# A change to a kernel

A Trainium2 kernel in Tile for eight cores. Each change is traced through the code before it is run; then its result is given, and at the end why.

## The inputs

From the reference program:

~~~python
kernel_name = 'mk_recurrent_d1_jaxref_r2_92911a'
~~~

The reference program's inputs, by name, type and shape, before any split over the cores:

~~~text
L0_attn_x: bfloat16 [4, 1024, 1024]
L0_attn_Wq: bfloat16 [1024, 1024]
L0_attn_Wk: bfloat16 [256, 1024]
L0_attn_Wv: bfloat16 [256, 1024]
L0_attn_Wo: bfloat16 [1024, 1024]
L0_ffn_in_gamma: bfloat16 [1024]
L0_ffn_in_beta: bfloat16 [1024]
L0_ffn_agg_w: bfloat16 [1024, 1024]
L0_ffn_agg_b: bfloat16 [1024]
L0_ffn_pn_gamma: bfloat16 [1024]
L0_ffn_pn_beta: bfloat16 [1024]
L0_ffn_d1_w: bfloat16 [1024, 4096]
L0_ffn_d1_b: bfloat16 [4096]
L0_ffn_d2_w: bfloat16 [4096, 1024]
L0_ffn_d2_b: bfloat16 [1024]
L0_ffn_bc_w: bfloat16 [1024, 1024]
L0_ffn_bc_b: bfloat16 [1024]
L0_ffn_gate_w: bfloat16 [1024, 1024]
L0_ffn_gate_b: bfloat16 [1024]
L0_ffn_out_gamma: bfloat16 [1024]
L0_ffn_out_beta: bfloat16 [1024]
~~~

## The kernel

This version passes the check below.

~~~python
import numpy as np
import concourse.bass as bass
import concourse.tile as tile
from concourse import bass_isa, mybir
from concourse.masks import make_identity
from concourse.libnrt import (
    PhysicalAddress,
    get_dma_mask_from_physical,
    logical_to_physical_core_id,
)
F32 = mybir.dt.float32
BF16 = mybir.dt.bfloat16
AF = mybir.ActivationFunctionType
OP = mybir.AluOpType
AX = mybir.AxisListType
RED = bass_isa.ReduceOp
ENG = mybir.EngineType
ALL8 = ("core_a", "core_b", "hbm")
GROUPS = [list(range(8))]
def input_shard_spec():
    return {
        "L0_attn_x": (("core_a", "core_b"), None, None),
        "L0_attn_Wq": ("hbm", None),
        "L0_attn_Wk": ("hbm", None),
        "L0_attn_Wv": ("hbm", None),
        "L0_attn_Wo": ("hbm", None),
        "L0_ffn_agg_w": (None, "hbm"),
        "L0_ffn_agg_b": ("hbm",),
        "L0_ffn_d1_w": (None, ALL8),
        "L0_ffn_d1_b": (ALL8,),
        "L0_ffn_d2_w": (ALL8, None),
        "L0_ffn_bc_w": (None, "hbm"),
        "L0_ffn_bc_b": ("hbm",),
        "L0_ffn_gate_w": (None, "hbm"),
        "L0_ffn_gate_b": ("hbm",),
        "L0_ffn_out_gamma": ("hbm",),
        "L0_ffn_out_beta": ("hbm",),
    }
def route(arm, rank):
    lg = arm.logical
    dst = logical_to_physical_core_id(lg - lg % 8 + rank, arm.node_id_4, trn_type="TRN2")
    pa = PhysicalAddress.from_phys(dst)
    return pa, get_dma_mask_from_physical(arm.pa.phys, dst)
def bits(mask):
    return bin(mask).count("1")
def pick(mask, n):
    out, got = 0, 0
    for e in range(16):
        if mask >> e & 1 and got < n:
            out |= 1 << e
            got += 1
    return out
def kernel(tc, ins, outs):
    nc = tc.nc
    out = outs[0]
    i = {k.replace("L0_attn_", "").replace("L0_ffn_", ""): v for k, v in ins.items()}
    i = {k: v[:] for k, v in i.items()}
    x = i["x"]
    x = x.rearrange("b t c -> (b t) c")
    V, S, G, T, SP = nc.vector, nc.scalar, nc.gpsimd, nc.tensor, nc.sync
    eye = nc.inline_tensor(
        np.repeat(np.repeat(np.eye(4, dtype=np.float32), 2, axis=0)[:, None, :], 128, axis=1), name="eye4"
    )
    gat = nc.dram_tensor("gat", [4, 1024, 1024], BF16)
    from contextlib import ExitStack
    with ExitStack() as es:
        pool = lambda name, bufs=1: es.enter_context(tc.sbuf_pool(name=name, bufs=bufs))
        const, work = pool("const"), pool("work", 2)
        pp = es.enter_context(tc.psum_pool(name="ps", bufs=1))
        CH = [(0, 1), (2, 3), (4, 5), (6,), (7,)]
        NC = len(CH)
        chunk = {t: c for c, ts in enumerate(CH) for t in ts}
        r_agg = const.tile([4, 8, 128], BF16, name="r_agg")
        r_d2 = [const.tile([32, 8, 128], BF16, name=f"r_d2_{k}") for k in range(4)]
        yo = [const.tile([128, 4, 128 * len(CH[c])], BF16, name=f"yo{c}") for c in range(NC)]
        r_st = [const.tile([128, 4, 2], F32, name=f"r_st{c}") for c in range(2)]
        cc = es.enter_context(
            tc.collective(
                replica_groups=GROUPS,
                shared_outs=[r_agg[:]] + [r[:] for r in r_d2] + [t[:] for t in yo] + [t[:] for t in r_st] + [gat[:]],
                sems=17 + NC,
            )
        )
        s_agg, s_d2, s_st = cc.sems[0], cc.sems[1:5], cc.sems[5:7]
        s_y, s_out = cc.sems[9 : 9 + NC], cc.sems[9 + NC : 17 + NC]
        sent_y, sent_out = cc.sems[7], cc.sems[8]
        pid = SP.partition_id()
        h = pid & 1
        xt = const.tile([128, 8, 1024], BF16, name="xt", tag="xt")
        xv = x.rearrange("(t p) c -> p t c", p=128)
        wq_n = const.tile([128, 4, 1024], BF16, name="wq_n", tag="natA")
        wk_n = const.tile([128, 1024], BF16, name="wk_n")
        wv_n = const.tile([128, 1024], BF16, name="wv_n")
        wo_n = const.tile([128, 4, 2, 512], BF16, name="wo_n")
        gw = const.tile([128, 8, 512], BF16, name="gw")
        aw = const.tile([128, 8, 512], BF16, name="aw", tag="natB")
        d1 = const.tile([128, 8, 512], BF16, name="d1", tag="d1")
        d2 = const.tile([128, 4, 1024], BF16, name="d2", tag="d2")
        bw = const.tile([128, 8, 512], BF16, name="bw")
        xh = const.tile([128, 8, 512], BF16, name="xh")
        kp = lambda w: w.rearrange("(k p) o -> p k o", p=128)
        gam = const.tile([128, 512], BF16, name="gam")
        bet = const.tile([128, 512], BF16, name="bet")
        rowv = lambda a: a.rearrange("(o f) -> o f", o=1)
        held = []
        def ld(o, in_):
            d = SP.dma_start(out=o, in_=in_)
            if held:
                tc.add_manual_dep(d.ins, held[0].ins.name, mybir.DependencyInfo(mybir.DependencyClass.Sync, mybir.DependencyReason.DATA), reason="keep the DMA queues short for the send")
            return d
        def load(o, in_, n):
            step = 8 // n
            for k in range(0, 8, step):
                ld(o[:, k : k + step], in_[:, k : k + step])
        def ld_x(t):
            ld(xt[:, t, :], xv[:, t, :])
        xr8 = const.tile([8, 128], BF16, name="xr8")
        ld(xr8[:], x[1023, :].rearrange("(k p) -> k p", p=128))
        load(aw[:], kp(i["agg_w"]), 4)
        ld_x(0)
        ld_x(1)
        ld(wk_n[:], i["Wk"])
        ld_x(2)
        ld_x(3)
        ld(wv_n[:], i["Wv"])
        wqv = i["Wq"].rearrange("(o p) c -> p o c", p=128)
        for o in range(4):
            ld(wq_n[:, o, :], wqv[:, o, :])
        def loads2():
            load(d1[:], kp(i["d1_w"]), 4)
            for o in range(4):
                ld(d2[:, o, :], kp(i["d2_w"])[:, o, :])
            for t in range(4, 8):
                ld_x(t)
        def loads3():
            load(gw[:], kp(i["gate_w"]), 4)
            load(bw[:], kp(i["bc_w"]), 4)
            ld(gb[:], rowv(i["gate_b"]))
            ld(bcb[:], rowv(i["bc_b"]))
            for t in range(0, 8, 2):
                ld(xh[:, t : t + 2, :], xv[:, t : t + 2, bass.ds(h * 512, 512)])
            ld(gam[:], rowv(i["out_gamma"]).broadcast_to([128, 512]))
            ld(bet[:], rowv(i["out_beta"]).broadcast_to([128, 512]))
            wov = i["Wo"].rearrange("(o p) c -> p o c", p=128)
            for o in range(0, 4, 2):
                ld(wo_n[:, o : o + 2, 0, :], wov[:, o : o + 2, bass.ds(h * 512, 512)])
                ld(wo_n[:, o : o + 2, 1, :], wov[:, o : o + 2, bass.ds(512 - h * 512, 512)])
        sel = const.tile([128, 4], F32, name="sel")
        SP.dma_start(out=sel[:], in_=eye[bass.ds(pid, 1), :, :].rearrange("o p f -> (o p) f"))
        prm = const.tile([48, 128], BF16, name="prm")
        row = 0
        at = {}
        for nm in ["in_gamma", "in_beta", "agg_b", "pn_gamma", "pn_beta", "d1_b", "d2_b"]:
            n = i[nm].shape[0] // 128
            S.dma_start(out=prm[row : row + n, :], in_=i[nm].rearrange("(k p) -> k p", p=128))
            at[nm] = (row, n)
            row += n
        gb = const.tile([1, 512], BF16, name="gb")
        bcb = const.tile([1, 512], BF16, name="bcb")
        rowv = lambda a: a.rearrange("(o f) -> o f", o=1)
        nh = const.tile([128, 8], F32, name="nh")
        V.memset(nh[:], -0.5)
        ident = const.tile([128, 128], BF16, name="ident")
        make_identity(nc, ident[:])
        inv_n = const.tile([128, 128], F32, name="inv_n")
        V.memset(inv_n[:], 1.0 / 1024)
        ones_b = const.tile([1, 128], BF16, name="ones_b")
        V.memset(ones_b[:], 1.0)
        m_band0 = const.tile([128, 128], BF16, name="m_band0")
        V.memset(m_band0[:], 1.0)
        G.affine_select(out=m_band0[:], in_=m_band0[:], pattern=[[-1, 128]], compare_op=OP.is_gt, fill=0.0, base=0, channel_multiplier=1)
        G.memset(m_band0[0:4, :], 1.0)
        def ps_s(shape, dt, name):
            return pp.tile(shape, dt, tag="S", bufs=2, name=name)
        def ps_acc(shape, dt, name):
            return pp.tile(shape, dt, tag="acc", bufs=2, name=name)
        def ps_mm(shape, dt, name):
            return pp.tile(shape, dt, tag="mm", bufs=1, name=name)
        alt = {"on": True, "k": 0}
        def ps_b(shape, dt, name):
            alt["k"] ^= 1
            if alt["k"] and (alt["on"] or not chain):
                return (ps_ch if not chain else ps_acc)(shape, dt, name)
            return ps_mm(shape, dt, name)
        def ps_ch(shape, dt, name):
            return pp.tile(shape, dt, tag="ch", bufs=1, name=name)
        prmT = const.tile([128, 48], F32, name="prmT")
        def params():
            ptp = ps_s([128, 48], BF16, "ptp")
            T.transpose(ptp[:], prm[:, :], ident[0:48, 0:48])
            V.tensor_copy(out=prmT[:], in_=ptp[:])
        P = lambda nm: prmT[:, at[nm][0] : at[nm][0] + at[nm][1]]
        perblk = lambda a, n: a.rearrange("p (k o) -> p k o", o=1).broadcast_to([128, a.shape[1], n])
        xnT = const.tile([128, 8, 1024], BF16, name="xnT")
        mr = const.tile([128, 8, 2], F32, name="mr")
        flip = [0]
        first_ops = []
        def evac(o, in_):
            flip[0] ^= 1
            if flip[0]:
                V.tensor_copy(out=o, in_=in_)
            else:
                S.copy(out=o, in_=in_)
        def ln_tile(t):
            st = work.tile([128, 2, 6], F32, name="st")
            for k in range(2):
                bn = V.bn_stats(out=st[:, k, :], in_=xt[:, t, k * 512 : k * 512 + 512])
                tc.add_manual_dep(bn.ins, first_ops[0].ins.name, mybir.DependencyInfo(mybir.DependencyClass.NoSync, mybir.DependencyReason.DATA), reason="the chain's start goes first")
            V.bn_aggr(out=mr[:, t, :], in_=st[:])
            V.tensor_scalar(out=mr[:, t, 1:2], in0=mr[:, t, 1:2], scalar1=1e-5, scalar2=None, op0=OP.add)
            G.tensor_tensor(out=mr[:, t, 1:2], in0=mr[:, t, 1:2], in1=nh[:, 0:1], op=OP.pow)
            xn_t = work.tile([128, 1024], BF16, name="xn_t")
            V.tensor_scalar(out=xn_t[:], in0=xt[:, t, :], scalar1=mr[:, t, 0:1], scalar2=mr[:, t, 1:2], op0=OP.subtract, op1=OP.mult)
            ps = ps_s([128, 8, 128], BF16, "tps")
            for k in range(8):
                T.transpose(ps[:, k, :], xn_t[:, k * 128 : k * 128 + 128], ident[:])
            S.copy(out=xnT[:, :, t * 128 : t * 128 + 128], in_=ps[:])
        def w_tr(src, dst):
            ps = ps_s([128, 8, 128], BF16, "tps")
            for k in range(8):
                T.transpose(ps[:, k, :], src(k), ident[:])
            evac(dst, ps[:])
        wkT = const.tile([128, 8, 128], BF16, name="wkT")
        wvT = const.tile([128, 8, 128], BF16, name="wvT")
        wqT = const.tile([128, 8, 4, 2, 64], BF16, name="wqT")
        woT = const.tile([128, 2, 4, 512], BF16, name="woT")
        th2 = const.tile([128, 2, 8, 4], F32, name="th2")
        th = th2[:, 0]
        def chain_ln(t2, n, dst, eps, twice=False):
            V.tensor_tensor(out=t2[:, 1], in0=t2[:, 0], in1=t2[:, 0], op=OP.mult)
            ps = ps_ch([128, 16 * n], F32, "cps")
            T.matmul(ps[:], lhsT=inv_n[:], rhs=t2.rearrange("p a k b -> p (a k b)"), start=True, stop=True)
            sm = work.tile([128, 2, n], F32, name=f"sm_{n}")
            V.tensor_reduce(out=sm[:], in_=ps[:].rearrange("p (a k b) -> p a b k", a=2, k=8), axis=AX.X, op=OP.add)
            m2 = work.tile([128, n], F32, name=f"m2_{n}")
            V.tensor_tensor(out=m2[:], in0=sm[:, 0], in1=sm[:, 0], op=OP.mult)
            if twice:
                V.tensor_tensor(out=m2[:], in0=sm[:, 1], in1=m2[:], op=OP.subtract)
                V.tensor_scalar(out=m2[:], in0=m2[:], scalar1=1.0 + eps[1], scalar2=eps[0] * eps[1], op0=OP.mult, op1=OP.add)
            else:
                V.scalar_tensor_tensor(out=m2[:], in0=sm[:, 1], scalar=eps, in1=m2[:], op0=OP.add, op1=OP.subtract)
            G.tensor_tensor(out=m2[:], in0=m2[:], in1=nh[:, 0:n], op=OP.pow)
            V.tensor_tensor(out=dst, in0=t2[:, 0], in1=sm[:, 0].rearrange("p (o b) -> p o b", o=1).broadcast_to([128, 8, n]), op=OP.subtract)
            return m2
        chain = []
        def stage(gap, cost):
            return lambda f: chain.append((gap, cost, f))
        def stats_mm(t2, n):
            V.tensor_tensor(out=t2[:, 1], in0=t2[:, 0], in1=t2[:, 0], op=OP.mult)
            ps = ps_ch([128, 16 * n], F32, "cps")
            T.matmul(ps[:], lhsT=inv_n[:], rhs=t2.rearrange("p a k b -> p (a k b)"), start=True, stop=True)
            sm = work.tile([128, 2, n], F32, name=f"sm_{n}")
            V.tensor_reduce(out=sm[:], in_=ps[:].rearrange("p (a k b) -> p a b k", a=2, k=8), axis=AX.X, op=OP.add)
            m2 = work.tile([128, n], F32, name=f"m2_{n}")
            V.tensor_tensor(out=m2[:], in0=sm[:, 0], in1=sm[:, 0], op=OP.mult)
            return sm, m2
        bcol = lambda a, k: a.rearrange("p (o b) -> p o b", o=1).broadcast_to([128, k, a.shape[1]])
        xl2 = const.tile([128, 2, 8, 1], F32, name="xl2")
        xz = const.tile([128, 8, 1], F32, name="xz")
        xln = const.tile([128, 8, 1], BF16, name="xln")
        identf = const.tile([128, 128], F32, name="identf")
        G.tensor_copy(out=identf[:], in_=ident[:])
        @stage(0.0, 0.1)
        def _():
            xps = ps_ch([128, 8], BF16, "xps")
            T.transpose(xps[:], xr8[:], ident[0:8, 0:8])
            V.tensor_copy(out=xl2[:, 0, :, 0], in_=xps[:])
        @stage(0.6, 0.2)
        def _():
            sm, m2 = stats_mm(xl2[:], 1)
            V.tensor_tensor(out=m2[:], in0=sm[:, 1], in1=m2[:], op=OP.subtract)
            V.tensor_scalar(out=m2[:], in0=m2[:], scalar1=1.0 + 1e-6, scalar2=1e-11, op0=OP.mult, op1=OP.add)
            G.tensor_tensor(out=m2[:], in0=m2[:], in1=nh[:, 0:1], op=OP.pow)
            V.tensor_tensor(out=xz[:], in0=xl2[:, 0], in1=bcol(sm[:, 0], 8), op=OP.subtract)
            params()
            V.scalar_tensor_tensor(out=xz[:], in0=xz[:], scalar=m2[:, 0:1], in1=perblk(P("in_gamma"), 1), op0=OP.mult, op1=OP.mult)
            first_ops.append(V.tensor_tensor(out=xln[:], in0=xz[:], in1=perblk(P("in_beta"), 1), op=OP.add))
        asb = const.tile([128, 4], F32, name="asb")
        @stage(1.6, 0.8)
        def _():
            aps = ps_ch([128, 4], F32, "aps")
            for m in range(4):
                for k in range(8):
                    T.matmul(aps[:, m : m + 1], lhsT=aw[:, k, m * 128 : m * 128 + 128], rhs=xln[:, k, :], start=k == 0, stop=k == 7)
            V.tensor_tensor(out=asb[:], in0=aps[:], in1=P("agg_b"), op=OP.add)
        atb = const.tile([4, 128], BF16, name="atb")
        @stage(0.4, 0.3)
        def _():
            ats = ps_ch([4, 128], F32, "ats")
            T.transpose(ats[:], asb[:], identf[:])
            V.tensor_copy(out=atb[:], in_=ats[:])
            inc = cc.remote_dma_broadcast_einops(r_agg[:], atb[:], remote_sem=s_agg, repeat="R p f -> S p R f")
            held[:] = [cc.last_trigger]
            loads2()
            held[:] = []
            cc.wait_inc(s_agg, inc, acquire=[r_agg[:]])
        pnb = const.tile([128, 8], BF16, name="pnb")
        d1b = const.tile([128, 4], F32, name="d1b")
        @stage(4.5, 0.3)
        def _():
            tps = ps_ch([128, 8, 4], F32, "thp")
            for r in range(8):
                T.matmul(tps[:, r, :], lhsT=r_agg[:, r, :], rhs=ident[0:4, 0:4], start=True, stop=True)
            V.tensor_copy(
                out=th.rearrange("p (h m) b -> p h m b", h=2),
                in_=tps[:].rearrange("p (b h) m -> p h m b", h=2),
            )
        def chain_step(step):
            tz = work.tile([128, 8, 4], F32, name="tzc")
            tT = work.tile([128, 8, 4], BF16, name="tT")
            rstd = []
            @stage(1.2, 0.25)
            def _():
                sm, m2 = stats_mm(th2[:], 4)
                V.tensor_tensor(out=tz[:], in0=th, in1=bcol(sm[:, 0], 8), op=OP.subtract)
                V.tensor_tensor(out=tT[:], in0=tz[:], in1=perblk(P("pn_gamma"), 4), op=OP.mult)
                V.scalar_tensor_tensor(out=m2[:], in0=sm[:, 1], scalar=1e-6, in1=m2[:], op0=OP.add, op1=OP.subtract)
                G.tensor_tensor(out=m2[:], in0=m2[:], in1=nh[:, 0:4], op=OP.pow)
                V.tensor_tensor(out=th, in0=th, in1=perblk(P("d2_b"), 4), op=OP.add)
                rstd.append(m2)
            if step == 0:
                @stage(0.3, 0.8)
                def _():
                    V.tensor_copy(out=pnb[:], in_=P("pn_beta"))
                    fps = ps_s([128, 4], F32, "fps")
                    for m in range(4):
                        for k in range(8):
                            T.matmul(fps[:, m : m + 1], lhsT=d1[:, k, m * 128 : m * 128 + 128], rhs=pnb[:, k : k + 1], start=k == 0, stop=k == 7)
                    V.tensor_tensor(out=d1b[:], in0=fps[:], in1=P("d1_b"), op=OP.add)
            hg = work.tile([128, 4, 4], BF16, name="hg")
            @stage(1.6, 0.8)
            def _():
                hps = ps_ch([128, 4, 4], F32, "hps")
                for m in range(4):
                    for k in range(8):
                        T.matmul(hps[:, m, :], lhsT=d1[:, k, m * 128 : m * 128 + 128], rhs=tT[:, k, :], start=k == 0, stop=k == 7)
                hs = work.tile([128, 4, 4], F32, name="hs")
                V.tensor_tensor(out=hs[:], in0=hps[:], in1=bcol(rstd[0][:], 4), op=OP.mult)
                V.tensor_tensor(out=hs[:], in0=hs[:], in1=perblk(d1b[:], 4), op=OP.add)
                S.activation(out=hg[:], in_=hs[:], func=AF.Gelu)
            ob = work.tile([32, 128], BF16, name="ob")
            o32 = work.tile([128, 32], BF16, name="o32")
            @stage(2.5, 0.8)
            def _():
                ops = ps_ch([128, 8, 4], F32, "ops")
                for n in range(8):
                    for m in range(4):
                        T.matmul(ops[:, n, :], lhsT=d2[:, m, n * 128 : n * 128 + 128], rhs=hg[:, m, :], start=m == 0, stop=m == 3)
                V.tensor_copy(out=o32[:], in_=ops[:].rearrange("p n b -> p (n b)"))
            @stage(0.5, 0.1)
            def _():
                tp2 = ps_ch([32, 128], BF16, "tp2")
                T.transpose(tp2[:], o32[:], ident[:])
                V.tensor_copy(out=ob[:], in_=tp2[:])
                inc = cc.remote_dma_broadcast_einops(r_d2[step][:], ob[:], remote_sem=s_d2[step], repeat="R p f -> S p R f")
                if step == 0:
                    held[:] = [cc.last_trigger]
                    loads3()
                    held[:] = []
                cc.wait_inc(s_d2[step], inc, acquire=[r_d2[step][:]])
            @stage(4.3, 0.3)
            def _():
                rps = ps_ch([128, 8, 4], F32, "rps")
                for r in range(8):
                    T.matmul(rps[:].rearrange("p n b -> p (n b)"), lhsT=r_d2[step][:, r, :], rhs=ident[0:32, 0:32], start=r == 0, stop=r == 7)
                V.tensor_tensor(out=th, in0=rps[:], in1=th, op=OP.add)
        for step in range(4):
            chain_step(step)
        BCh = const.tile([128, 512], BF16, name="BCh")
        @stage(1.3, 2.4)
        def _():
            tsel = const.tile([128, 8, 4], F32, name="tsel")
            V.tensor_tensor(out=tsel[:], in0=th, in1=sel[:].rearrange("p (o b) -> p o b", o=1).broadcast_to([128, 8, 4]), op=OP.mult)
            town = const.tile([128, 8], F32, name="town")
            V.tensor_reduce(out=town[:], in_=tsel[:], axis=AX.X, op=OP.add)
            trep = const.tile([128, 8, 128], BF16, name="trep")
            V.tensor_copy(out=trep[:], in_=perblk(town[:], 128))
            bps = ps_ch([128, 512], F32, "bps")
            for k in range(8):
                T.matmul(bps[:], lhsT=trep[:, k, :], rhs=bw[:, k, :], start=k == 0, stop=False)
            T.matmul(bps[:], lhsT=ones_b[:], rhs=bcb[:], start=False, stop=True)
            V.tensor_scalar(out=BCh[:], in0=bps[:], scalar1=0.5, scalar2=None, op0=OP.mult)
            clock["bc"] = True
        kT = const.tile([128, 1024], BF16, name="kT")
        qT = const.tile([128, 4, 1024], BF16, name="qT")
        va = const.tile([128, 8, 2, 65], BF16, name="va")
        G.memset(va[:], 1.0)
        vs = const.tile([128, 2, 65], BF16, name="vs")
        G.memset(vs[:], 0.0)
        def parts(alloc, mms, done, cost):
            st = {}
            def unit(j):
                if j == 0:
                    st["ps"] = alloc()
                for f in mms[j : j + 3]:
                    f(st["ps"])
                if j + 3 >= len(mms):
                    done(st["ps"])
            return [(cost * min(3, len(mms) - j), lambda j=j: unit(j)) for j in range(0, len(mms), 3)]
        def proj_k(c):
            return parts(
                lambda: ps_b([128, 512], F32, "kps"),
                [lambda ps, k=k: T.matmul(ps[:], lhsT=wkT[:, k, :], rhs=xnT[:, k, c * 512 : c * 512 + 512], start=k == 0, stop=k == 7) for k in range(8)],
                lambda ps: S.copy(out=kT[:, c * 512 : c * 512 + 512], in_=ps[:]), 0.27)
        def proj_v(c):
            def mm(ps, t):
                for k in range(8):
                    T.matmul(ps[:, t], lhsT=xnT[:, k, (c * 4 + t) * 128 : (c * 4 + t) * 128 + 128], rhs=wvT[:, k, :], start=k == 0, stop=k == 7)
            def done(ps):
                S.copy(out=va[:, c * 4 : c * 4 + 4, :, 0:64], in_=ps[:])
                if c == 0:
                    G.tensor_copy(out=vs[0:4], in_=va[0:4, 0])
            return parts(lambda: ps_b([128, 4, 2, 64], F32, "vps"), [lambda ps, t=t: mm(ps, t) for t in range(4)], done, 0.5)
        def proj_q(c, o):
            return parts(
                lambda: ps_b([128, 512], F32, "qps"),
                [lambda ps, k=k: T.matmul(ps[:], lhsT=wqT[:, k, o, :, :].rearrange("p a d -> p (a d)"), rhs=xnT[:, k, c * 512 : c * 512 + 512], start=k == 0, stop=k == 7) for k in range(8)],
                lambda ps: (evac if c == 0 else S.copy)(qT[:, o, c * 512 : c * 512 + 512], ps[:]), 0.27)
        def wq_tr(ob):
            ps = ps_s([128, 8, 128], BF16, "tps")
            for k in range(8):
                T.transpose(ps[:, k, :], wq_n[:, ob, k * 128 : k * 128 + 128], ident[:])
            o0, half = (2 * ob) % 4, ob // 2
            evac(wqT[:, :, o0 : o0 + 2, half, :], ps[:].rearrange("p k (a d) -> p k a d", a=2))
        m_diag = const.tile([128, 128], BF16, name="m_diag")
        G.memset(m_diag[:], 1.0)
        G.affine_select(out=m_diag[:], in_=m_diag[:], pattern=[[1, 128]], compare_op=OP.is_ge, fill=0.0, base=0, channel_multiplier=-1)
        m_band = const.tile([128, 128], BF16, name="m_band")
        G.memset(m_band[:], 1.0)
        G.affine_select(out=m_band[:], in_=m_band[:], pattern=[[-1, 128]], compare_op=OP.is_gt, fill=0.0, base=0, channel_multiplier=1)
        yn = [const.tile([128, len(CH[c]), 4, 128], BF16, name=f"yn{c}") for c in range(NC)]
        yT = [const.tile([128, 4, 128 * len(CH[c])], BF16, name=f"yT{c}") for c in range(NC)]
        rl = const.tile([128, NC, 4, 4], F32, name="rl")
        def attention(c, os):
            ts = CH[c]
            wide = len(os) == 2
            seg = []
            for p, o in enumerate(os):
                for kb in range(max(0, ts[0] - 4), ts[-1] + 1):
                    qs = [t for t in ts if kb <= t <= kb + 4]
                    seg.append((kb, qs[0], len(qs), False, o, p if wide else qs[0] - ts[0]))
                qs = [t for t in ts if t >= 5]
                if qs:
                    seg.append((0, qs[0], len(qs), True, o, p if wide else qs[0] - ts[0]))
            seg.sort(key=lambda s: -s[2])
            groups = []
            for s in seg:
                for g in groups:
                    if sum(x[2] for x in g) + s[2] <= 4:
                        g.append(s)
                        break
                else:
                    groups.append([s])
            left = [sum(1 for g in groups for s in g if s[5] <= p < s[5] + s[2]) for p in range(2)]
            st = {"begun": False}
            units = []
            def scores(grp):
                n = sum(s[2] for s in grp) * 128
                sc = ps_s([128, 2, 512], F32, "sc")
                pos = 0
                for kb, t0, nt, sink, o, _ in grp:
                    for e in range(2):
                        T.matmul(sc[:, e, pos : pos + nt * 128], lhsT=kT[e * 64 : e * 64 + 64, kb * 128 : kb * 128 + 128], rhs=qT[e * 64 : e * 64 + 64, o, t0 * 128 : (t0 + nt) * 128], start=True, stop=True)
                    pos += nt * 128
                pt = work.tile([128, 2, 512], BF16, name="pt", bufs=4)
                S.activation(out=pt[:, :, 0:n], in_=sc[:, :, 0:n], func=AF.Exp, scale=0.125)
                def masks():
                    if ("m", id(grp)) in st:
                        return
                    st["m", id(grp)] = True
                    dve(0.4)
                    pos = 0
                    for kb, t0, nt, sink, _, _ in grp:
                        for t in range(t0, t0 + nt):
                            blk = pt[:, :, pos : pos + 128]
                            m = m_diag if t == kb else m_band0 if kb == 0 else m_band
                            if sink or kb < t < kb + 4:
                                pass
                            elif c >= 1:
                                V.tensor_tensor(out=blk, in0=blk, in1=m[:].rearrange("p (o f) -> p o f", o=1).broadcast_to([128, 2, 128]), op=OP.mult)
                            elif t == kb:
                                G.affine_select(out=blk, in_=blk, pattern=[[0, 2], [1, 128]], compare_op=OP.is_ge, fill=0.0, base=0, channel_multiplier=-1)
                            elif t == kb + 4 and kb == 0:
                                G.tensor_tensor(out=blk, in0=blk, in1=m_band0[:].rearrange("p (o f) -> p o f", o=1).broadcast_to([128, 2, 128]), op=OP.mult)
                            elif t == kb + 4:
                                G.affine_select(out=blk, in_=blk, pattern=[[0, 2], [-1, 128]], compare_op=OP.is_gt, fill=0.0, base=0, channel_multiplier=1)
                            pos += 128
                st["f", id(grp)] = masks
                if clock["man"]:
                    after(0.9, masks)
                else:
                    masks()
                st[id(grp)] = pt
            def values(grp, last):
                if not st["begun"]:
                    st["acc"] = ps_acc([128, 2, 2, 65], F32, "acc")
                acc, pt = st["acc"], st[id(grp)]
                st["f", id(grp)]()
                pos = 0
                for kb, t0, nt, sink, _, p in grp:
                    for tt in range(p, p + nt):
                        left[tt] -= 1
                        for e in range(2):
                            rhs = vs[:, e, :] if sink else va[:, kb, e, :]
                            T.matmul(acc[:, tt, e, :], lhsT=pt[:, e, pos : pos + 128], rhs=rhs, start=not st["begun"], stop=left[tt] == 0, skip_group_check=True)
                            st["begun"] = True
                        pos += 128
                def norm():
                    dve(0.43)
                    o = os[0]
                    if wide:
                        r, dst = rl[:, c, o : o + 2, 0:2], yn[c][:, 0, o : o + 2, :]
                    else:
                        r, dst = rl[:, c, o, :].rearrange("p (t e) -> p t e", t=2), yn[c][:, :, o, :]
                    V.reciprocal(out=r, in_=acc[:, :, :, 64])
                    V.tensor_tensor(
                        out=dst.rearrange("p t (e d) -> p t e d", e=2),
                        in0=acc[:, :, :, 0:64],
                        in1=r.rearrange("p t (e x) -> p t e x", x=1).broadcast_to([128, 2, 2, 64]), op=OP.mult)
                if last and clock["man"] and os[-1] < 3:
                    after(0.3, norm)
                elif last:
                    norm()
            for gi, grp in enumerate(groups):
                n = sum(s[2] for s in grp)
                units.append((0.2 + n * 0.08, lambda grp=grp: scores(grp), 0.1 + n * 0.11, lambda grp=grp, last=gi == len(groups) - 1: values(grp, last)))
            return units
        slow = {}
        sl_m = const.tile([128, 512], F32, name="sl_m")
        sl_x = const.tile([128, 512], F32, name="sl_x")
        sl_b = const.tile([128, 128], F32, name="sl_b")
        def safe_rows(ps, c, t, e):
            if not slow:
                slow["s"] = const.tile([128, 6, 512], F32, name="sl_s", tag="d1")
                slow["p"] = const.tile([128, 6, 512], BF16, name="sl_p", tag="d2")
            sl_s, sl_p = slow["s"], slow["p"]
            kbs = list(range(max(0, t - 4), t + 1)) + ([0] if t >= 5 else [])
            n = len(kbs)
            hd = slice(e * 64, e * 64 + 64)
            low = -3.0e38
            for j, kb in enumerate(kbs):
                T.matmul(ps[:, j % 2, :], lhsT=kT[hd, kb * 128 : kb * 128 + 128], rhs=qT[hd, :, t * 128 : t * 128 + 128], start=True, stop=True)
                blk = sl_s[:, j, :].rearrange("p (o q) -> p o q", o=4)
                if kb == t - 4 == 0 and j == 0:
                    V.tensor_scalar(out=sl_b[:], in0=m_band0[:], scalar1=1.0, scalar2=-low, op0=OP.subtract, op1=OP.mult)
                    V.tensor_tensor(out=blk, in0=ps[:, j % 2, :].rearrange("p (o q) -> p o q", o=4), in1=sl_b[:].rearrange("p (o q) -> p o q", o=1).broadcast_to([128, 4, 128]), op=OP.add)
                    continue
                V.tensor_copy(out=sl_s[:, j, :], in_=ps[:, j % 2, :])
                if j == 5:
                    G.affine_select(out=blk, in_=blk, pattern=[[0, 4], [0, 128]], compare_op=OP.is_ge, fill=low, base=3, channel_multiplier=-1)
                elif kb == t:
                    G.affine_select(out=blk, in_=blk, pattern=[[0, 4], [1, 128]], compare_op=OP.is_ge, fill=low, base=0, channel_multiplier=-1)
                elif kb == t - 4:
                    G.affine_select(out=blk, in_=blk, pattern=[[0, 4], [-1, 128]], compare_op=OP.is_gt, fill=low, base=0, channel_multiplier=1)
            V.tensor_reduce(out=sl_m[:], in_=sl_s[:, 0:n, :].rearrange("p j f -> p f j"), axis=AX.X, op=OP.max)
            G.partition_all_reduce(sl_x[:], sl_m[:], 128, RED.max)
            V.tensor_tensor(out=sl_s[:, 0:n, :], in0=sl_s[:, 0:n, :], in1=sl_x[:].rearrange("p (j f) -> p j f", j=1).broadcast_to([128, n, 512]), op=OP.subtract)
            S.activation(out=sl_p[:, 0:n, :], in_=sl_s[:, 0:n, :], func=AF.Exp, scale=0.125)
            V.tensor_reduce(out=sl_m[:], in_=sl_p[:, 0:n, :].rearrange("p j f -> p f j"), axis=AX.X, op=OP.add)
            G.partition_all_reduce(sl_x[:], sl_m[:], 128, RED.add)
            V.reciprocal(out=sl_x[:], in_=sl_x[:])
            for j, kb in enumerate(kbs):
                T.matmul(ps[hd, 0, :], lhsT=va[:, kb, e, 0:64], rhs=sl_p[:, j, :], start=j == 0, stop=j == n - 1)
            V.tensor_tensor(out=yT[c][hd, :, (t - CH[c][0]) * 128 : (t - CH[c][0]) * 128 + 128], in0=ps[hd, 0, :].rearrange("p (o q) -> p o q", o=4), in1=sl_x[hd, :].rearrange("p (o q) -> p o q", o=4), op=OP.mult)
        okt = const.tile([128, 2, 4, 4], F32, name="okt")
        okm = const.tile([128, NC], F32, name="okm")
        unsafe = const.tile([1, NC], mybir.dt.int32, name="unsafe")
        flags = {}
        def check_rows(c):
            n = 2 * len(CH[c])
            r = rl[:, c, :, 0:n]
            ok = okt[:, :, :, 0:n]
            V.tensor_scalar(out=ok[:, 0], in0=r, scalar1=1e20, scalar2=None, op0=OP.is_le)
            V.scalar_tensor_tensor(out=ok[:, 1], in0=r, scalar=1e-30, in1=ok[:, 0], op0=OP.is_ge, op1=OP.mult)
            V.tensor_reduce(out=okm[:, c : c + 1], in_=ok[:, 1], axis=AX.XY, op=OP.min)
        def check_all(c0):
            ps = (ps_mm if alt["k"] and not chain else ps_ch)([1, 1], F32, "okps")
            T.matmul(ps[:], lhsT=okm[:, c0 : c0 + 1], rhs=inv_n[:, 0:1], start=True, stop=True)
            V.tensor_scalar(out=unsafe[:, c0 : c0 + 1], in0=ps[:], scalar1=0.1249, scalar2=None, op0=OP.is_lt)
        def guard(c):
            bad = nc.values_load(unsafe[0:1, c : c + 1], engines=[ENG.PE, ENG.Activation, ENG.DVE, ENG.Pool] + ([ENG.SP] if waiting else []), min_val=0, max_val=1)
            with tc.If(bad > 0):
                ps = ps_s([128, 2, 512], F32, "slps")
                for t in CH[c]:
                    for e in range(2):
                        safe_rows(ps, c, t, e)
        def y_tr(c):
            nt = len(CH[c])
            ps = ps_s([128, 4, nt, 128], BF16, "yps")
            for o in range(4):
                for t in range(nt):
                    T.transpose(ps[:, o, t, :], yn[c][:, t, o, :], ident[:])
            dve(0.3 * nt)
            V.tensor_copy(out=yT[c][:], in_=ps[:].rearrange("p o t q -> p o (t q)"))
        waiting = []
        def y_send(c):
            mine = waiting[:]
            waiting.clear()
            for arm in tc.SwitchCoreId([ENG.Pool, ENG.SP] if mine else [ENG.Pool]):
                pa, mask = route(arm, (arm.logical % 8) ^ 1)
                cc.remote_dma(yo[c][:], yT[c][:], remote_sem=s_y[c], local_sem=sent_y, pid=pa.pnc, routing_id=pa.rid, dma_engine_mask=mask)
                for t in mine:
                    if arm.logical % 8 == 0:
                        store(t)
            cc.wait_inc(s_y[c], 16, acquire=[yo[c][:]])
        uq = const.tile([128, 2, 8, 512], BF16, name="uq", tag="xt")
        u, xq = uq[:, 0], uq[:, 1]
        st2 = const.tile([128, 8, 2], F32, name="st2")
        sg = u
        def gate(t):
            def done(ps):
                S.activation(out=sg[:, t, :], in_=ps[:], func=AF.Tanh, scale=0.5)
                def vec():
                    dve(0.53)
                    V.tensor_scalar(out=sg[:, t, :], in0=sg[:, t, :], scalar1=1.0, scalar2=None, op0=OP.add)
                    V.tensor_scalar(out=xq[:, t, :], in0=xh[:, t, :], scalar1=mr[:, t, 0:1], scalar2=mr[:, t, 1:2], op0=OP.subtract, op1=OP.mult)
                    clock["gates"] += 1
                if clock["man"]:
                    after(0.8, vec)
                else:
                    vec()
            mms = [lambda ps: T.matmul(ps[:], lhsT=ones_b[:], rhs=gb[:], start=True, stop=False)]
            mms += [lambda ps, k=k: T.matmul(ps[:], lhsT=xnT[:, k, t * 128 : t * 128 + 128], rhs=gw[:, k, :], start=False, stop=k == 7) for k in range(8)]
            return parts(lambda: ps_b([128, 512], F32, "gps"), mms, done, 0.27)
        pair = lambda a: a.rearrange("p (o f) -> p o f", o=1).broadcast_to([128, 2, 512])
        def u_a(t):
            ut = u[:, t : t + 2, :]
            V.tensor_tensor(out=ut, in0=ut, in1=pair(BCh[:]), op=OP.mult)
            V.tensor_tensor(out=ut, in0=ut, in1=xq[:, t : t + 2, :], op=OP.add)
        def u_b(t):
            st = work.tile([128, 6], F32, name="st6")
            V.bn_stats(out=st[:], in_=u[:, t, :])
            V.bn_aggr(out=st2[:, t, :], in_=st[:])
        def stats(c):
            s2 = slice(4 * c, 4 * c + 4)
            for arm in tc.SwitchCoreId([ENG.Pool]):
                pa, mask = route(arm, (arm.logical % 8) ^ 1)
                cc.remote_dma(r_st[c][:], st2[:, s2, :], remote_sem=s_st[c], pid=pa.pnc, routing_id=pa.rid, dma_engine_mask=mask)
        def stats_in(c):
            s2 = slice(4 * c, 4 * c + 4)
            cc.wait_inc(s_st[c], 16, acquire=[r_st[c][:]], expected_ns=5000)
            own, oth = st2[:, s2, :], r_st[c]
            V.tensor_tensor(out=mu[:, s2], in0=own[:, :, 0], in1=oth[:, :, 0], op=OP.add)
            V.tensor_scalar(out=mu[:, s2], in0=mu[:, s2], scalar1=-0.5, scalar2=None, op0=OP.mult)
            V.tensor_tensor(out=df[:, s2], in0=own[:, :, 0], in1=oth[:, :, 0], op=OP.subtract)
            V.tensor_tensor(out=df[:, s2], in0=df[:, s2], in1=df[:, s2], op=OP.mult)
            V.tensor_tensor(out=rs[:, s2], in0=own[:, :, 1], in1=oth[:, :, 1], op=OP.add)
            V.tensor_scalar(out=rs[:, s2], in0=rs[:, s2], scalar1=0.5, scalar2=1e-6, op0=OP.mult, op1=OP.add)
            V.scalar_tensor_tensor(out=rs[:, s2], in0=df[:, s2], scalar=0.25, in1=rs[:, s2], op0=OP.mult, op1=OP.add)
            G.tensor_tensor(out=rs[:, s2], in0=rs[:, s2], in1=nh[:, 0:4], op=OP.pow)
            G.tensor_tensor(out=mu[:, s2], in0=mu[:, s2], in1=rs[:, s2], op=OP.mult)
        mu = const.tile([128, 8], F32, name="mu")
        rs = const.tile([128, 8], F32, name="rs")
        df = const.tile([128, 8], F32, name="df")
        g_tz = {}
        def g_a(t):
            for tt in (t, t + 1):
                V.tensor_scalar(out=u[:, tt, :], in0=u[:, tt, :], scalar1=rs[:, tt : tt + 1], scalar2=mu[:, tt : tt + 1], op0=OP.mult, op1=OP.add)
            ut = u[:, t : t + 2, :]
            V.tensor_tensor(out=ut, in0=ut, in1=pair(gam[:]), op=OP.mult)
        def g_b(t):
            ut = u[:, t : t + 2, :]
            V.tensor_tensor(out=ut, in0=ut, in1=pair(bet[:]), op=OP.add)
            def act():
                g_tz[t] = work.tile([128, 2, 512], BF16, name="tz", bufs=2)
                S.activation(out=g_tz[t][:], in_=ut, func=AF.Tanh)
                slack.insert(0, (clock["t"] + 1.4, 0.94, lambda: g_c(t)))
            after(clock["dv"] - clock["t"] + 0.15, act)
        def g_c(t):
            g_done.add(t)
            ut = u[:, t : t + 2, :]
            V.tensor_scalar(out=g_tz[t][:], in0=g_tz[t][:], scalar1=1.0, scalar2=None, op0=OP.add)
            V.tensor_tensor(out=ut, in0=g_tz[t][:], in1=ut, op=OP.mult)
        osb = const.tile([128, 8, 512], BF16, name="outsb", tag="natB")
        wo_p = const.tile([128, 4, 2, 4, 2, 64], BF16, name="wo_p", tag="natA")
        def wo_copy(ob):
            G.tensor_copy(out=wo_p[:, ob], in_=wo_n[:, ob].rearrange("p s (a o d) -> p s o a d", a=2, d=64))
        def wo_tr(ob):
            ps = ps_b([128, 2, 4, 128], BF16, "wops")
            for s in range(2):
                for o in range(4):
                    T.transpose(ps[:, s, o, :], wo_p[:, ob, s, o, :, :].rearrange("p a d -> p (a d)"), ident[:])
            S.copy(out=woT[:, :, :, ob * 128 : ob * 128 + 128], in_=ps[:])
        def out_proj(t):
            c = chunk[t]
            tt = t - CH[c][0]
            def done(ps):
                dve(0.94)
                V.tensor_tensor(out=u[:, t, :], in0=ps[:], in1=u[:, t, :], op=OP.mult)
                V.tensor_tensor(out=osb[:, t, :], in0=u[:, t, :], in1=xh[:, t, :], op=OP.add)
                pend.append((clock["t"] + 2.5, lambda: send_out(t)))
            def alloc():
                while t - t % 2 not in g_done:
                    (slack or later).pop(0)[-1]()
                return ps_b([128, 512], F32, "sps")
            mms = [
                lambda ps, s=s, o=o: T.matmul(ps[:], lhsT=(yT if s == 0 else yo)[c][:, o, tt * 128 : tt * 128 + 128], rhs=woT[:, s, o, :], start=s == 0 and o == 0, stop=s == 1 and o == 3)
                for s in range(2) for o in range(4)
            ]
            return parts(alloc, mms, done, 0.27)
        def store(t):
            rows = slice(t * 128, t * 128 + 128)
            cc.wait_inc(s_out[t], 56, acquire=[gat[:, rows, :]])
            SP.dma_start(out=out[0, rows, 512:1024], in_=gat[0, rows, 512:1024])
            SP.dma_start(out=out[1:4, rows, :], in_=gat[1:4, rows, :])
        def send_arm(arm, t, hold):
            rows = slice(t * 128, t * 128 + 128)
            src = osb[:, t, :]
            dst = lambda ap, b, h: ap[b, rows, h * 512 : h * 512 + 512]
            r = arm.logical % 8
            if r:
                pa, mask = route(arm, 0)
                cc.remote_dma(dst(gat, r // 2, r % 2), src, remote_sem=s_out[t], local_sem=sent_out, pid=pa.pnc, routing_id=pa.rid, dma_engine_mask=pick(mask, 8))
            else:
                SP.dma_start(out=dst(out, 0, 0), in_=src)
                if not hold:
                    store(t)
            if t == 7:
                cc.wait_inc(sent_y, 16 * NC, acquire_for_writing=[a[:] for a in yT], block_collective=True)
                if r:
                    cc.wait_inc(sent_out, 8 * 8, acquire_for_writing=[osb[:]], block_collective=True)
        def send_out(t):
            hold = t in (0, 2, 4) or clock["hold"]
            for arm in tc.SwitchCoreId([ENG.Pool, ENG.SP]):
                send_arm(arm, t, hold)
            if hold:
                waiting.append(t)
        COST = {}
        clock = {"t": 0.0, "chain": 0.0, "bc": False, "n": 0, "gates": 0, "u": 0, "dv": 0.0, "man": False, "hold": False}
        pend, later, g_done = [], [], set()
        slack = []
        def dve(cost):
            clock["dv"] = max(clock["dv"], clock["t"]) + cost
        def fill():
            while clock["dv"] <= clock["t"] + 0.2:
                k = next((k for k, q in enumerate(slack) if q[0] <= clock["t"]), None)
                if k is None:
                    return
                _, cost, f = slack.pop(k)
                dve(cost)
                f()
        def end_half(half):
            stats(half)
            def arrive():
                dve(0.6)
                stats_in(half)
                for t in (4 * half, 4 * half + 2):
                    slack.append((clock["t"] + 2.2, 1.25, lambda t=t: g_a(t)))
                    slack.append((clock["t"] + 2.2, 0.6, lambda t=t: g_b(t)))
            after(clock["dv"] - clock["t"] + 3.5, arrive)
        def push_u(k):
            slack.append((clock["t"], 1.2, lambda: u_a(2 * k)))
            slack.append((clock["t"], 0.68, lambda: u_b(2 * k)))
            def last():
                u_b(2 * k + 1)
                if k % 2:
                    after(clock["dv"] - clock["t"] + 0.1, lambda: end_half(k // 2))
            slack.append((clock["t"], 0.68, last))
        def after(dt, f):
            at_ = clock["t"] + dt
            k = len(later)
            while k and later[k - 1][0] > at_:
                k -= 1
            later.insert(k, (at_, f))
        def step_chain(most=99):
            while chain and most and clock["chain"] + chain[0][0] <= clock["t"] + 0.35:
                most -= 1
                gap, cost, f = chain.pop(0)
                f()
                clock["t"] += cost
                clock["chain"] = clock["t"]
        manual = ExitStack()
        def run(cost, f, *a):
            step_chain()
            if clock["bc"] and not clock["man"]:
                clock["man"] = True
                manual.enter_context(tc.manual_schedule(engines={ENG.DVE, ENG.Activation}))
            while clock["bc"] and 2 * clock["u"] + 2 <= clock["gates"]:
                push_u(clock["u"])
                clock["u"] += 1
            for q in (later, pend):
                while q and q[0][0] <= clock["t"]:
                    q.pop(0)[1]()
            if clock["man"]:
                fill()
            f(*a)
            clock["t"] += COST.get(clock["n"], cost)
            clock["n"] += 1
        def flush(hold=False):
            clock["hold"] = hold
            while pend:
                pend.pop(0)[1]()
            clock["hold"] = False
        def halve():
            V.tensor_scalar(out=gam[:], in0=gam[:], scalar1=0.5, scalar2=None, op0=OP.mult)
            V.tensor_scalar(out=bet[:], in0=bet[:], scalar1=0.5, scalar2=None, op0=OP.mult)
        marked = set()
        def mix(c, work_, carry=(), hold=True, pad=0.0):
            seq, late = [], list(carry)
            for cs, fs, cv, fv in A(c):
                seq.append((cs, fs))
                late.append((cv, fv))
                if len(late) > 2:
                    seq.append(late.pop(0))
            cv, fv = late[-1]
            def last():
                fv()
                check_rows(c)
                marked.add(c)
            late[-1] = (cv, last)
            if not hold:
                seq, late = seq + late, []
            total, work_total = sum(q[0] for q in seq), pad + sum(w[0] for ws in work_ for w in ws)
            state = {"done": 0.0}
            def attend():
                q = seq.pop(0)
                run(*q)
                state["done"] += q[0]
            spent = 0.0
            for ws in work_:
                for j, w in enumerate(ws):
                    if w[1] in (y_tr, check_all) and w[2] not in marked:
                        while w[2] not in marked:
                            attend()
                        for _ in range(2):
                            attend()
                    run(*w)
                    spent += w[0]
                    ahead = 0.2 if j == len(ws) - 1 else -0.3
                    while seq and state["done"] < total * spent / work_total + ahead:
                        attend()
            while seq:
                attend()
            return late
        A = lambda c: [u_ for os in (((0,), (1,), (2,), (3,)) if len(CH[c]) == 2 else ((0, 1), (2, 3))) for u_ in attention(c, os)]
        wtr = lambda w_n, dst: (0.9, w_tr, lambda k: w_n[:, k * 128 : k * 128 + 128], dst[:])
        def runs(units):
            for w in units:
                run(*w)
        flat = lambda ls: [w for l in ls for w in l]
        with tc.manual_schedule(engines={ENG.PE}):
            for _ in range(4):
                clock["t"] = clock["chain"] + chain[0][0]
                step_chain(1)
            run(1.0, ln_tile, 0)
            run(1.0, ln_tile, 1)
            run(*wtr(wk_n, wkT))
            run(1.0, ln_tile, 2)
            run(1.0, ln_tile, 3)
            run(*wtr(wv_n, wvT))
            runs(proj_k(0))
            runs(proj_v(0))
            for ob in range(4):
                run(0.7, wq_tr, ob)
            for o in range(4):
                runs(proj_q(0, o))
            alt["on"] = False
            first = [[(0.7, ln_tile, t)] for t in range(4, 8)] + [proj_k(1), proj_v(1)]
            q1 = [proj_q(1, o) for o in range(4)]
            gates = [gate(t) for t in range(8)]
            outs_ = [out_proj(t) for t in range(8)]
            one = lambda c, f, *a: [(c, f) + a]
            wt = [one(0.8, wo_tr, ob) for ob in range(4)]
            run(0.0, halve)
            held_ = mix(0, first + gates[0:1])
            for ob in range(4):
                run(0.0, wo_copy, ob)
            with tc.manual_schedule(engines={ENG.Pool, ENG.SP}):
                send = lambda c: [one(0.0, flush, True), one(0.5, guard, c), one(0.0, y_send, c)]
                held_ = mix(1, gates[1:2] + [one(0.6, y_tr, 0)] + gates[2:3] + [one(0.1, check_all, 0)] + gates[3:4] + send(0) + gates[4:8] + [wt[0], q1[0], wt[1], q1[1], wt[2], q1[2], wt[3]], held_)
                while chain:
                    clock["t"] = max(clock["t"], clock["chain"] + chain[0][0])
                    step_chain()
                held_ = mix(2, [one(0.1, check_all, 1), one(0.6, y_tr, 1), outs_[0], q1[3]] + send(1) + [outs_[1], outs_[2]], held_)
                held_ = mix(3, [one(0.1, check_all, 2), one(0.6, y_tr, 2), outs_[3][:2]] + send(2) + [outs_[3][2:], outs_[4]], held_)
                mix(4, [one(0.1, check_all, 3), one(0.4, y_tr, 3), outs_[5][:1]] + send(3) + [outs_[5][1:]], held_, False, 2.0)
                run(*outs_[6][0])
                run(*outs_[6][1])
                run(0.1, check_all, 4)
                run(0.4, y_tr, 4)
                run(0.0, flush, True)
                run(*outs_[6][2])
                run(0.5, guard, 4)
                run(0.0, y_send, 4)
                flush()
                runs(outs_[7])
                flush()
                manual.close()
~~~

## The check

Each version is built for the chip and then run in the instruction-level simulator with its race detector on. The run must end, and the outputs must be finite and agree with the reference within bounds. A version can fail by a data race, a semaphore race, a deadlock, NaN or inf, wrong values, a read of memory that it has not written, or a refusal by the build. The simulator fills memory that was never written with NaN and refuses most reads of bytes that still belong to an earlier tile. Tile gives a tile its slot at its first write; tiles of one tag take their slots in the order in which the code first writes them, while other ready work may be reordered; a deadlock over slots is found when the kernel is built. The race detector takes semaphore waits and drains, with what follows from them, as order. Queue order serves between TensorE's matmuls and transposes, except in the row-tile case below; on another engine it does not order a compute instruction's write after an earlier compute instruction's read, whatever the distance. It also counts as data races, when nothing orders them, two engines on one PSUM bank and 32-partition quadrant, reads included; two matmuls from different row tiles of one tiling mode into one bank and quadrant; and two Pool instructions in which different Q7 cores both read or both write the same 16 partitions, the cores being counted from each operand's start partition. A wait on an engine's compute instruction covers its earlier compute instructions. Most reads of SBUF or PSUM bytes last written under another tensor's name are refused, padding included.

## Change 1, to the kernel above

~~~diff
--- before.py
+++ after.py
@@ -116,8 +116,8 @@
             ld(xt[:, t, :], xv[:, t, :])
         xr8 = const.tile([8, 128], BF16, name="xr8")
         ld(xr8[:], x[1023, :].rearrange("(k p) -> k p", p=128))
+        ld_x(0)
         load(aw[:], kp(i["agg_w"]), 4)
-        ld_x(0)
         ld_x(1)
         ld(wk_n[:], i["Wk"])
         ld_x(2)
@@ -147,12 +147,12 @@
                 ld(wo_n[:, o : o + 2, 1, :], wov[:, o : o + 2, bass.ds(512 - h * 512, 512)])
         sel = const.tile([128, 4], F32, name="sel")
         SP.dma_start(out=sel[:], in_=eye[bass.ds(pid, 1), :, :].rearrange("o p f -> (o p) f"))
-        prm = const.tile([48, 128], BF16, name="prm")
+        prm = [const.tile([20, 128], BF16, name="prma"), const.tile([28, 128], BF16, name="prmb")]
         row = 0
         at = {}
         for nm in ["in_gamma", "in_beta", "agg_b", "pn_gamma", "pn_beta", "d1_b", "d2_b"]:
             n = i[nm].shape[0] // 128
-            S.dma_start(out=prm[row : row + n, :], in_=i[nm].rearrange("(k p) -> k p", p=128))
+            S.dma_start(out=prm[0][row : row + n, :] if row < 20 else prm[1][row - 20 : row - 20 + n, :], in_=i[nm].rearrange("(k p) -> k p", p=128))
             at[nm] = (row, n)
             row += n
         gb = const.tile([1, 512], BF16, name="gb")
@@ -185,10 +185,11 @@
         def ps_ch(shape, dt, name):
             return pp.tile(shape, dt, tag="ch", bufs=1, name=name)
         prmT = const.tile([128, 48], F32, name="prmT")
-        def params():
-            ptp = ps_s([128, 48], BF16, "ptp")
-            T.transpose(ptp[:], prm[:, :], ident[0:48, 0:48])
-            V.tensor_copy(out=prmT[:], in_=ptp[:])
+        def params(k):
+            n = (20, 28)[k]
+            ptp = ps_s([128, n], BF16, "ptp")
+            T.transpose(ptp[:], prm[k][:, :], ident[0:n, 0:n])
+            V.tensor_copy(out=prmT[:, 20 * k : 20 * k + n], in_=ptp[:])
         P = lambda nm: prmT[:, at[nm][0] : at[nm][0] + at[nm][1]]
         perblk = lambda a, n: a.rearrange("p (k o) -> p k o", o=1).broadcast_to([128, a.shape[1], n])
         xnT = const.tile([128, 8, 1024], BF16, name="xnT")
@@ -205,7 +206,8 @@
             st = work.tile([128, 2, 6], F32, name="st")
             for k in range(2):
                 bn = V.bn_stats(out=st[:, k, :], in_=xt[:, t, k * 512 : k * 512 + 512])
-                tc.add_manual_dep(bn.ins, first_ops[0].ins.name, mybir.DependencyInfo(mybir.DependencyClass.NoSync, mybir.DependencyReason.DATA), reason="the chain's start goes first")
+                if t:
+                    tc.add_manual_dep(bn.ins, first_ops[0].ins.name, mybir.DependencyInfo(mybir.DependencyClass.NoSync, mybir.DependencyReason.DATA), reason="the chain's start goes first")
             V.bn_aggr(out=mr[:, t, :], in_=st[:])
             V.tensor_scalar(out=mr[:, t, 1:2], in0=mr[:, t, 1:2], scalar1=1e-5, scalar2=None, op0=OP.add)
             G.tensor_tensor(out=mr[:, t, 1:2], in0=mr[:, t, 1:2], in1=nh[:, 0:1], op=OP.pow)
@@ -272,7 +274,7 @@
             V.tensor_scalar(out=m2[:], in0=m2[:], scalar1=1.0 + 1e-6, scalar2=1e-11, op0=OP.mult, op1=OP.add)
             G.tensor_tensor(out=m2[:], in0=m2[:], in1=nh[:, 0:1], op=OP.pow)
             V.tensor_tensor(out=xz[:], in0=xl2[:, 0], in1=bcol(sm[:, 0], 8), op=OP.subtract)
-            params()
+            params(0)
             V.scalar_tensor_tensor(out=xz[:], in0=xz[:], scalar=m2[:, 0:1], in1=perblk(P("in_gamma"), 1), op0=OP.mult, op1=OP.mult)
             first_ops.append(V.tensor_tensor(out=xln[:], in0=xz[:], in1=perblk(P("in_beta"), 1), op=OP.add))
         asb = const.tile([128, 4], F32, name="asb")
@@ -839,10 +841,13 @@
                 run(*w)
         flat = lambda ls: [w for l in ls for w in l]
         with tc.manual_schedule(engines={ENG.PE}):
-            for _ in range(4):
+            for k in range(4):
                 clock["t"] = clock["chain"] + chain[0][0]
                 step_chain(1)
-            run(1.0, ln_tile, 0)
+                if k == 1:
+                    params(1)
+                    ln_tile(0)
+            clock["t"] += 1.0
             run(1.0, ln_tile, 1)
             run(*wtr(wk_n, wkT))
             run(1.0, ln_tile, 2)
~~~

### Trace

1. The hunks in order.
 - Loads: `ld_x(0)` moves ahead of `load(aw[:], ...)`; touches `xt[:, 0, :]` and the SP queue.
 - `prm` [48,128] becomes a list of `prma` [20,128] and `prmb` [28,128], pool `const`; the seven ACT-issued loads pick one by `row`.
 - `params()` becomes `params(k)`: a PSUM tile `ptp` [128,n] of tag S, and a column slice of `prmT`.
 - `ln_tile`: the NoSync edge to `first_ops[0]` is skipped for t = 0.
 - Stage 1 calls `params(0)`.
 - Main: after chain stage 1, `params(1)` and `ln_tile(0)`; the `run(1.0, ln_tile, 0)` becomes `clock["t"] += 1.0`.

2. Load order. `held` is `[]` when `ld_x(0)` is called, so `ld` adds no edge. Destination `xt[:, 0, :]` and the four `aw` pieces are disjoint tiles. The readers, among them `bn_stats` and the `aps` matmuls, get their waits from Tile. No buffer is reused at this point: `uq` (tag xt) and `osb` (tag natB) come much later. Closed.

3. Does any parameter straddle the boundary at 20? Shapes: `r_agg` and `aw` give 512 agg outputs per core, so `agg_b` has 4 rows; the `P("d1_b")` add is into `d1b` [128,4], so 4 rows. Rows: in_gamma 0–7, in_beta 8–15, agg_b 16–19, pn_gamma 20–27, pn_beta 28–35, d1_b 36–39, d2_b 40–47.
 With `row < 20` the first three go to `prm[0]` rows 0–7, 8–15, 16–19. The others use `row - 20`: `prm[1]` rows 0–7, 8–15, 16–19, 20–27. Both tiles are covered completely, 20 and 28 rows, so neither transpose reads an unwritten row. The conditional expression chooses between two whole slices, so its precedence is as intended.

4. Is the transpose legal and right? k = 0: input [20,128], identity `ident[0:20, 0:20]`, output [128,20] bf16. k = 1: [28,128], `ident[0:28, 0:28]`, output [128,28]. Input and output dtype are both bf16. The Trainium skill says that a 2-byte PE transpose writes pairs of slots as 4-byte words, and that an odd count spoils the last half-word; 20 and 28 are even, the step is one and the start is the tile's start, so each element lands at its own place. Both operands start at partition 0. All 128 output partitions are written, and the copy reads just n columns.
 Destinations: `20 * k : 20 * k + n` is 0:20 and 20:48. `at` still holds global rows, so `P("pn_gamma")` is `prmT[:, 20:28]`, and `P("d2_b")` is 40:48. Every column is written once.

5. Is every `P(...)` read after its write in code order? Chain list: 0 `xps`, 1 stats, 2 `aps`, 3 `ats`, 4 `thp`, 5 the first step's statistics. Stage 1 runs `params(0)` and then reads in_gamma and in_beta, columns 0:16. The loop at k = 1 runs stage 1 and then `params(1)`, before k = 2 reads agg_b (16:20). The first read of columns at or above 20 is stage 5 (`pn_gamma`, `d2_b`), after both. Tile thus sees true read-after-write edges. `prmT` is written by DVE and read by DVE; Tile inserts the semaphore that the skill demands for a same-engine read after write. Closed.

6. PSUM slots of tag S, two buffers, each 2 banks because `sc` is 4 KiB. First writes in PE order are now `ptp0` (slot 0), `ptp1` (slot 1), `tps` of tile 0 (slot 0 again), `tps` of tile 1 (slot 1). `tps` 0 waits for the DVE copy of `ptp0`, which depends on the first transpose only. `tps` 1 waits for the copy of `ptp1`. The ACT copy of `tps` 0 into `xnT` releases slot 0 for `wk`'s transposes. Could a cycle appear because PE is under `manual_schedule`? PE order: xps, stats matmul, ptp0, ptp1, eight transposes of tile 0, 32 aps matmuls, ats. The eight transposes need `xn_t`, hence `mr`, the Pool pow, `nh`, `ident` and the `xt[:, 0]` load. None of these needs aps, ats, the broadcast or `loads2`. No cycle. Tag ch (one buffer) keeps the order xps, cps, aps, ats, since neither `params(1)` nor `ln_tile(0)` uses it.

7. Does the removed edge protect data? It is `DependencyClass.NoSync` with the reason "the chain's start goes first", so it emits no semaphore. For t = 0 DVE's operands are `xt[:, 0]`, `st`, `mr[:, 0]` and `xn_t`; none is shared with stage 1. DVE may run tile 0's statistics before the chain's operations: a scheduling difference alone. For t = 1 to 7, `first_ops[0]` exists, appended in stage 1. In `work` (two buffers), `st` and `xn_t` still get tile 0 first and tile 1 second; `sm_1` and `m2_1` belong to stage 1 alone. Closed.

8. Pool: the pow of tile 0 works on [128,1] operands at start partition 0, so each core keeps its own 16 partitions; stage 1's pow is of the same kind. No two cores meet on one partition group. The in-place `mr[:, 0, 1:2]` is ordered with DVE by Tile. PE row position: K of 20, 28 and 128 all start at row 0, and each S slot is in banks of its own; successive owners of a slot are separated by the evacuation. No bank conflict.

9. The emission clock. Formerly `run` called `step_chain()` first: after stage 3 the chain time equals `t` and the next gap is 4.5, against 0.35, so nothing fired; `later` and `pend` were empty and `clock["bc"]` False. It then added `COST.get(n, 1.0)`, with `COST` empty. The new line adds the same 1.0; `n` is one less, which only indexes the empty `COST`. At `run(1.0, ln_tile, 1)` the test is 4.5 <= 1.35, false as before. The whole later sequence, including sends, waits and guards, keeps its order. The new loop variable `k` is captured by no closure: every lambda or nested function using `k` binds it, assigns its own or, as in `push_u`, takes the parameter of the function around it.

10. Space. Const tiles come to about 190,800 bytes per partition with one 256-byte `prm`: the large ones are `xt` and `xnT` at 16,384 each, tag d1 at 12,288 (`sl_s`), and fifteen 8,192-byte groups (`r_d2`, `yo`, natA, `wo_n`, `gw`, natB, d2, `bw`, `xh`, `wqT`, `woT`, `qT`, `yn`, `yT` and, nearly, the 2 KiB weight tiles together). `work` adds about 17,900: `pt` 8,192, `xn_t` 4,096, `tz` 4,096, small tiles about 1,480. Total about 208,700; the second tile adds 256, giving about 208,950 against about 212,800. Rounding every small tile to 128 bytes adds about 3,900, which leaves about nothing. It still fits without that rounding; under it the space is about used up. PSUM is 4 + 2 + 1 + 1 = 8 banks, unchanged.

11. The `repeat`/broadcast traffic: each core delays its stage-3 send behind tile 0's transposes, but `s_agg` counts and `inc` are the same, and no core's send depends on another core's receipt at that point. No semaphore is altered.

12. Weighing. No step left a fault. The riskiest new access is the read of `prmT[:, 20:48]` by the chain, closed by `if k == 1: params(1)` standing before stage 5; next is the S-slot order under manual PE, closed by the absence of any dependence of tile 0 on later PE work. The small residue is the space margin. The forecast is that the version passes with the same values.

Verdict before the run: it passes the check (chance of passing: 94 in 100).

### Result

The version passed the check.

## Why change 1 passed

A near version deadlocked:

~~~text
concourse.bass_interp.DeadlockException: Deadlock detected!
Tile sl_p_1263 (needed by I-1260, BassTileConditionalBlock from kernel.py::584) is waiting for a slot of tag 'd2' of pool 'const' (bufs=1); all of that tag's slots are held by d2_128.
If the tiles on a line above must be live at the same time, raise bufs= for their tag or give some of them another tag.
Core 0, ins I-1326, BassTileSwitchBlock from kernel.py::601 deadlocked waiting for instruction I-1308, InstTensorTensor from kernel.py::566 to complete in instruction I-1326
[cut]
~~~

From that version to this one:

~~~diff
--- before.py
+++ after.py
@@ -848,4 +848,5 @@
                     params(1)
                     ln_tile(0)
+            clock["t"] += 1.0
             run(1.0, ln_tile, 1)
             run(*wtr(wk_n, wkT))
~~~

Settled by the emission clock. `safe_rows`, emitted inside `guard`, first writes `sl_p` under tag `d2`, whose one slot belongs to the weight tile `d2` until its last reader is done. Those readers are the chain's `ops` matmuls, so all four steps' must be emitted before `guard(0)`. Only `step_chain` decides that: it emits a stage once `clock["chain"] + chain[0][0] <= clock["t"] + 0.35`. The `while chain:` drain stands after the `mix` that holds `send(0)`, too late to help.

Calling `ln_tile(0)` directly skips the 1.0 that `run(1.0, ln_tile, 0)` added. `clock["t"] += 1.0` restores it, so the stages fall due at the same emission points as in the passing kernel.

The near version lacks just that line. The message says `sl_p_1263` waits for tag `d2`, held by `d2_128`, on behalf of a conditional block. The last step's `ops` stage was emitted behind `guard(0)`: the guard waits for the slot, and the slot for matmuls placed after the guard. The message does not name the stage, but the unit costs do: summed from the end of chain stage 3, with chain costs left out on both sides, that stage falls due at 43.81 and `guard(0)` is emitted at 43.28; with the line the stage is emitted at 40.13 and the guard at 44.28. The later switch block's wait on I-1308 is likely `y_send` behind the guard's `yT` write.

The slot rule comes from the message and the stated Tile behaviour.

On a chip. No chip run of this version is shown, and a pass in the simulator leaves that open.

The trace in hindsight. Step 9 decided it: the replacement line "adds the same 1.0", so the later sequence, "including sends, waits and guards, keeps its order". The recount agrees: 4.5 against 0.35 before, 4.5 against 1.35 at `ln_tile` 1, and `COST` stays empty. It did not say what a lost 1.0 would cost, the `d2` slot, and step 12 ranked `prmT` and slot order S first instead.

Step 10's space sum holds on recount: 190,812 plus 17,864 plus 256 is 208,932, and rounding to 128 bytes adds 3,932, leaving about nothing of the about 208 KiB. The pass settles that the build found room; step 6's absence of a cycle is settled for the build too.

To carry over. When a unit is moved out of a helper that also advances an emission clock, check that the clock still advances equally, and that every reader of a one-slot tile is still emitted before the block that takes the slot over.
